# A change to a kernel

A Trainium2 kernel in Tile. Each change is traced through the code before it is run; then its result is given, and at the end why.

## The inputs

From the reference program:

~~~python
kernel_name = 'mk_macaron_d1_jaxref_r4_484ca6'
~~~

The reference program's inputs, by name, type and shape:

~~~text
L0_attn_x: float32 [32, 512, 256]
L0_attn_Wq: float32 [256, 256]
L0_attn_Wk: float32 [256, 256]
L0_attn_Wv: float32 [256, 256]
L0_attn_Wf: float32 [256, 256]
L0_attn_g_norm_w: float32 [64]
L0_attn_Wo: float32 [256, 256]
L0_ffn_m1: float32 [256, 64]
L0_ffn_m2: float32 [64, 16, 64]
L0_ffn_mb: float32 [16, 64]
L0_ffn_w1: float32 [256, 16, 64]
L0_ffn_w2: float32 [64, 16, 256]
L0_ffn_b2: float32 [256]
~~~

## The kernel

This version passes the check below. Parts that the changes do not touch are left out, as marked.

~~~python
from contextlib import ExitStack
import concourse.bass as bass
import concourse.tile as tile
from concourse import mybir
from concourse._compat import with_exitstack
F32 = mybir.dt.float32
F32R = mybir.dt.float32r
BF16 = mybir.dt.bfloat16
I32 = mybir.dt.int32
AF = mybir.ActivationFunctionType
ALU = mybir.AluOpType
AX = mybir.AxisListType
PSUM = bass.MemoryType.PSUM
P = 128
LN_EPS = 1e-5
NORM_EPS = 1e-5
ROUND = 1.5 * 2.0**14
ROUND2 = 1.5 * 2.0**24
BIG = 2.0**120
F_MAX = 2.0**36
E_MAX = 2.0**98
NLV = 7
SF = 0
SE = NLV + 1
NSLOT = NLV + 2
def _tables():
    import numpy as np
    i = np.arange(P)[:, None]
    t = np.arange(P)[None, :]
    cum = np.zeros((P, 4, P), np.float32)
    cum[:, 0] = i <= t
    cum[:, 1] = -1.0 * (i > t)
    cum[:, 2] = 1.0
    cum[:, 3] = -1.0
    fi, gi = i % 64, t % 64
    pick = np.where(fi == gi, 1.0, 0.0) - np.where(fi < gi, 1.0, 0.0)
    pick = np.where(fi == 63, np.where(gi == 63, 0.0, -1.0), pick)
    pick = np.where(i // 64 == t // 64, pick, 0.0) * BIG
    tri = np.zeros((P, NSLOT, P), np.float32)
    am = np.zeros((P, NLV + 1, P), np.float32)
    tri[:, SF] = i > t
    tri[:, SE] = i <= t
    am[:, 0] = (i == t) & (t % 2 == 0)
    for lv in range(1, NLV + 1):
        n = 1 << lv
        h = n // 2
        late = t % n >= h
        ref = t // n * n + (h if lv == 1 else h - 1)
        tri[:, lv] = np.where(late, (i > ref) & (i <= t), (i > t) & (i <= ref))
        am[:, lv] = late & (i // n == t // n) & ((i % n < h) | ((lv == 1) & (i == t)))
    return {
        "cum": cum,
        "causal": (i <= t).astype(np.float32),
        "pick": pick.astype(np.float32),
        "ident": np.eye(P, dtype=np.float32),
        "tri": tri,
        "am": am,
    }
def _late(ap, lv):
    names = "abc"[: len(ap.shape) - 1]
    outer = " ".join(names)
    h = 1 if lv == 0 else 1 << (lv - 1)
    v = ap.rearrange(f"{outer} (n u h) -> {outer} n u h", u=2, h=h)
    idx = tuple([slice(None)] * (len(names) + 1) + [0 if lv == 0 else 1])
    return v[idx]
@with_exitstack
def macaron_kernel(
    ctx: ExitStack,
    tc: tile.TileContext,
    x: bass.AP,
    wq: bass.AP,
    wk: bass.AP,
    wv: bass.AP,
    wf: bass.AP,
    g_norm_w: bass.AP,
    wo: bass.AP,
    m1: bass.AP,
    m2: bass.AP,
    mb: bass.AP,
    w1: bass.AP,
    w2: bass.AP,
    b2: bass.AP,
    cum_d: bass.AP,
    causal_d: bass.AP,
    pick_d: bass.AP,
    ident_d: bass.AP,
    tri_d: bass.AP,
    am_d: bass.AP,
    out: bass.AP,
):
    nc = tc.nc
    NB, T, DM = x.shape
    H, DK = 4, 64
    NP = H // 2
    NCH = T // P
    KC = DM // P
    D1, D2 = mb.shape
    FF = D1 * D2
    NFC = FF // P
    DL = m1.shape[1]
    TU = 2 * P
    NU = T // TU
    G = 512 // D2
    def bc(ap, axis, n):
        a = ap.unsqueeze(axis)
        shape = list(a.shape)
        shape[axis] = n
        return a.to_broadcast(shape)
    cp = ctx.enter_context(tc.tile_pool(name="const", bufs=1))
    fast = ctx.enter_context(ExitStack())
    def pool(stack, name, bufs=1, psum=False):
        if psum:
            return stack.enter_context(tc.tile_pool(name=name, bufs=bufs, space=PSUM))
        return stack.enter_context(tc.tile_pool(name=name, bufs=bufs))
    fp, sp, kp = (pool(fast, n) for n in ("ffn", "seq", "chunk"))
    ps_m, ps_f, ps_a, ps_s = (
        pool(fast, n, k, True) for n, k in (("ps_m", 2), ("ps_f", 2), ("ps_a", 3), ("ps_s", 1))
    )
    xs = {}
    def load_x(b):
        t = sp.tile([P, NCH, DM], F32, tag="x", name=f"x_{b}", bufs=4)
        nc.sync.dma_start(out=t, in_=x[b].rearrange("(c p) d -> p c d", p=P))
        xs[b] = t
    def split(name, shape, src_load, tag, pool, bufs=1):
        st = pool.tile(shape, F32, tag=tag, name=f"st_{name}", bufs=bufs)
        src_load(st)
        hl = cp.tile([shape[0], 2] + shape[1:], F32R, tag=name, name=f"{name}_hl")
        nc.scalar.copy(hl[:, 0], st)
        nc.vector.tensor_sub(hl[:, 1], st, hl[:, 0])
        return hl
    ident = cp.tile([P, P], F32, tag="ident", name="ident")
    nc.sync.dma_start(out=ident, in_=ident_d)
    load_x(0)
    m1_hl = split(
        "m1", [P, KC, 2, DL],
        lambda st: [
            nc.sync.dma_start(out=st[:, :, u, :], in_=m1.rearrange("(kc p) l -> p kc l", p=P))
            for u in range(2)
        ], "xT", fp, 3,
    )
    m2_st = fp.tile([P, FF], F32, tag="hT", name="m2_st", bufs=2)
    for u in range(2):
        nc.sync.dma_start(out=m2_st[u * DL : (u + 1) * DL], in_=m2.rearrange("l a b -> l (a b)"))
    m2_a = cp.tile([P, FF], F32R, tag="m2a", name="m2_a")
    nc.scalar.copy(m2_a, m2_st)
    m2_b = cp.tile([DL + 2, FF], F32R, tag="m2b", name="m2_b")
    nc.vector.tensor_sub(m2_b[0:DL], m2_st[0:DL], m2_a[0:DL])
    mb_st = fp.tile([DL + 2, FF], F32, tag="hT", name="mb_st", bufs=2)
    mb_hi = fp.tile([DL + 2, FF], F32R, tag="eqT", name="mb_hi", bufs=3)
    for r in range(2):
        nc.sync.dma_start(
            out=mb_st[DL + r : DL + r + 1], in_=mb.rearrange("a b -> (a b)").unsqueeze(0)
        )
    rows = slice(DL, DL + 2)
    nc.scalar.copy(mb_hi[rows], mb_st[rows])
    sel = cp.tile([DL + 2, 1], F32, tag="sel", name="sel")
    nc.sync.dma_start(out=sel[rows], in_=ident_d[1:3, 2:3])
    nc.vector.scalar_tensor_tensor(
        m2_b[rows], mb_st[rows], sel[rows], mb_hi[rows], ALU.mult, ALU.subtract
    )
    sgn = cp.tile([DL + 2, 1], F32, tag="sgn", name="sgn")
    nc.vector.tensor_scalar(sgn[rows], sel[rows], 2.0, -1.0, ALU.mult, ALU.add)
    nc.vector.tensor_scalar(m2_b[rows], m2_b[rows], sgn[rows], None, ALU.mult)
    pick_f = kp.tile([P, P], F32, tag="aw", name="pick_f", bufs=5)
    nc.scalar.dma_start(out=pick_f, in_=pick_d)
    pick = cp.tile([P, P], BF16, tag="pick", name="pick")
    nc.vector.tensor_copy(pick, pick_f)
    w1_hl = split(
        "w1", [P, KC, FF],
        lambda st: nc.scalar.dma_start(out=st, in_=w1.rearrange("(kc p) a b -> p kc (a b)", p=P)),
        "hT", fp, 2,
    )
    w2_v = w2.rearrange("b (c u) m -> u b c m", u=2)
    w2_hl = split(
        "w2", [P, NFC, DM],
        lambda st: [
            nc.scalar.dma_start(out=st[u * D2 : (u + 1) * D2], in_=w2_v[u]) for u in range(2)
        ], "hT", fp, 2,
    )
    hb2 = cp.tile([P, DM], F32, tag="hb2", name="hb2")
    nc.scalar.dma_start(out=hb2, in_=b2.unsqueeze(0).to_broadcast([P, DM]))
    nc.vector.tensor_scalar_mul(hb2, hb2, 0.5)
    def proj(w):
        return lambda st: nc.sync.dma_start(out=st, in_=w.rearrange("(kc p) e -> p kc e", p=P))
    wq_hl = split("wq", [P, KC, DM], proj(wq), "qT", sp)
    wk_hl = split("wk", [P, KC, DM], proj(wk), "kT", sp)
    def load_vf(st):
        nc.sync.dma_start(out=st[:, :, 0:DM], in_=wv.rearrange("(kc p) e -> p kc e", p=P))
        nc.sync.dma_start(out=st[:, :, DM:], in_=wf.rearrange("(kc p) e -> p kc e", p=P))
    wvf_hl = split("wvf", [P, KC, 2 * DM], load_vf, "v", sp)
    gw = cp.tile([P, 1], F32, tag="gw", name="gw")
    for u in range(2):
        nc.sync.dma_start(out=gw[u * DK : (u + 1) * DK], in_=g_norm_w.unsqueeze(1))
    def load_wo(st):
        nc.sync.dma_start(out=st, in_=wo.rearrange("(kc p) e -> p kc e", p=P))
        nc.vector.tensor_scalar(st, st, gw, None, ALU.mult)
    wo_hl = split("wo", [P, KC, DM], load_wo, "ktok", sp)
    cum_st = sp.tile([P, 4, P], F32, tag="L", name="cum_st")
    nc.sync.dma_start(out=cum_st, in_=cum_d)
    cum = cp.tile([P, 4, P], F32R, tag="cum", name="cum")
    nc.scalar.copy(cum, cum_st)
    causal = cp.tile([P, P], F32, tag="causal", name="causal")
    nc.sync.dma_start(out=causal, in_=causal_d)
    one = cp.tile([P, 1], F32, tag="one", name="one")
    nc.gpsimd.memset(one, 1.0)
    eighth = cp.tile([P, 2], F32, tag="eighth", name="eighth")
    nc.gpsimd.memset(eighth[:, 0:1], 0.125)
    nc.gpsimd.memset(eighth[:, 1:2], -0.125)
    nc.scalar.preload_act_table_set("natural_log_exp_and_others")
    run = cp.tile([P, 8], F32, tag="run", name="run")
    nc.gpsimd.memset(run, 0.0)
    eqs, lr2s = [], []
    for n in range(2):
        t = cp.tile([P, D1, D2], BF16, tag=f"eq{n}", name=f"eq{n}")
        nc.gpsimd.memset(t.rearrange("p g d -> p (g d)"), 1.0)
        eqs.append(t)
        t = cp.tile([DL + 2, TU], F32R, tag=f"lr2{n}", name=f"lr2{n}")
        nc.gpsimd.memset(t.bitcast(F32), 1.0)
        lr2s.append(t)
    st = ps_s.tile([P, 2, NP, 2, DK], F32, tag="st", name="st")
    nc.vector.memset(st.rearrange("p i a u m -> p (i a u m)"), 0.0)
    def inv_sqrt(pool, var, n, scale, eps, name):
        v = pool.tile([P, n], F32, tag="rs_v", name=f"rsv_{name}", bufs=2)
        nc.vector.tensor_scalar(v, var, scale, eps, ALU.mult, ALU.add)
        return newton(pool, v, n, name)
    def newton(pool, v, n, name):
        y = pool.tile([P, n], F32, tag="rs_y", name=f"rsy_{name}", bufs=2)
        a = pool.tile([P, n], F32, tag="rs_a", name=f"rsa_{name}", bufs=2)
        nc.scalar.activation(y, v, AF.Ln)
        nc.scalar.activation(y, y, AF.Exp, scale=-0.5)
        nc.vector.tensor_mul(a, y, y)
        nc.vector.scalar_tensor_tensor(a, a, -0.5, v, ALU.mult, ALU.mult)
        nc.vector.scalar_tensor_tensor(y, a, 1.5, y, ALU.add, ALU.mult)
        return y
    def norm(xt, pool, name):
        st = pool.tile([P, NCH, 6], F32, tag="ln_st", name=f"st_{name}", bufs=2)
        mv = pool.tile([P, NCH, 2], F32, tag="ln_mv", name=f"mv_{name}", bufs=2)
        for c in range(NCH):
            nc.vector.bn_stats(st[:, c, :], xt[:, c, :])
            nc.vector.bn_aggr(mv[:, c, :], st[:, c, :])
        return mv, inv_sqrt(pool, mv[:, :, 1], NCH, 1.0, LN_EPS, name)
    def norm_transposed(xt, mv, rstd, c0, hi, lo, psum, tag, name):
        pt = psum.tile([P, KC, 2, P], F32, tag=tag, name=f"pxT_{name}")
        for n in range(2):
            c = c0 + n
            xn = kp.tile([P, DM], F32, tag="xn", name=f"xn_{name}_{c}", bufs=2)
# ... lines 247 to 251 left out
        ptv = pt.rearrange("p k n t -> p k (n t)")
        nc.scalar.copy(hi, ptv)
        nc.vector.tensor_sub(lo, ptv, hi)
    def mm3(o, ws, xs_, first=True, last=True, **kw):
        n = len(ws)
        for i in range(n):
            (wh, wl), (xh, xl) = ws[i], xs_[i]
            for j, (a, b_) in enumerate(((wh, xh), (wh, xl), (wl, xh))):
                nc.tensor.matmul(
                    o, a, b_, start=(first and i == 0 and j == 0),
                    stop=(last and i == n - 1 and j == 2), **kw,
                )
    n_eq, n_lr = [0], [0]
    def ffn_a(unit):
        xt, name, u, lnorm = unit["x"], unit["name"], unit["u"], unit["norm"]
        if u == 0:
            lnorm.append(norm(xt, fp, name))
            yield 0
        mv, rstd = lnorm[0]
        c0 = u * 2
        nm = f"{name}_{u}"
        xT = fp.tile([P, 2, KC, TU], F32R, tag="xT", name=f"xT_{nm}", bufs=3)
        unit["xT"] = xT
        norm_transposed(xt, mv, rstd, c0, xT[:, 0], xT[:, 1], ps_m, "ps", nm)
        nc.gpsimd.tensor_add(xt[:, c0 : c0 + 2, :], xt[:, c0 : c0 + 2, :], bc(hb2, 1, 2))
        yield 440
        pl = ps_m.tile([P, TU], F32, tag="ps", name=f"pl_{nm}")
# ... lines 279 to 283 left out
        lr = fp.tile([P, TU], F32R, tag="lr", name=f"lr_{nm}", bufs=2)
# ... lines 285 to 290 left out
        eqT = fp.tile([P, NFC, TU], BF16, tag="eqT", name=f"eqT_{nm}", bufs=3)
        unit["eqT"] = eqT
        for n in range(2):
            eq = eqs[n_eq[0] % 2]
            n_eq[0] += 1
            for hf in range(FF // 512):
                pm = ps_m.tile([P, G, D2], F32, tag="ps", name=f"pm_{nm}_{n}_{hf}")
                pmf = pm.rearrange("p g d -> p (g d)")
                cols = slice(hf * 512, (hf + 1) * 512)
                tok = slice(n * P, (n + 1) * P)
                nc.tensor.matmul(pmf, lr[:, tok], m2_a[:, cols], start=True, stop=False)
                nc.tensor.matmul(pmf, lr2[:, tok], m2_b[:, cols], start=False, stop=True)
                mx = fp.tile([P, G], F32, tag="mx", name=f"mx_{nm}_{n}_{hf}", bufs=2)
                nc.vector.tensor_reduce(mx, pm, AX.X, ALU.max)
                nc.vector.tensor_tensor(
                    eq[:, hf * G : (hf + 1) * G, 0 : D2 - 1], pm[:, :, 0 : D2 - 1],
                    bc(mx, 2, D2 - 1), ALU.is_equal,
                )
                yield 432
            nc.sync.dma_start_transpose(
                out=eqT[:, :, n * P : (n + 1) * P], in_=eq.rearrange("p g d -> p (g d)")
            )
    def ffn_w1(unit):
        xT, eqT = unit["xT"], unit["eqT"]
        nm = f"{unit['name']}_{unit['u']}"
        hT = fp.tile([P, 2, NFC, TU], F32R, tag="hT", name=f"hT_{nm}", bufs=2)
        unit["hT"] = hT
        for f2 in range(0, NFC, 2):
            pd = ps_f.tile([P, 2, TU], F32, tag="ps", name=f"pd_{nm}_{f2}")
            for i in range(2):
                fc = f2 + i
                fcols = slice(fc * P, (fc + 1) * P)
                nc.tensor.matmul(pd[:, i, :], pick, eqT[:, fc, :], start=True, stop=False)
                mm3(
                    pd[:, i, :],
                    [(w1_hl[:, 0, kc, fcols], w1_hl[:, 1, kc, fcols]) for kc in range(KC)],
                    [(xT[:, 0, kc], xT[:, 1, kc]) for kc in range(KC)], first=False,
                )
            hi, lo = hT[:, 0, f2 : f2 + 2, :], hT[:, 1, f2 : f2 + 2, :]
            nc.scalar.activation(hi, pd, AF.Relu)
            nc.vector.scalar_tensor_tensor(lo, pd, 0.0, hi, ALU.max, ALU.subtract)
            yield 1530
    def ffn_w2(unit):
        xt, hT, c0 = unit["x"], unit["hT"], unit["u"] * 2
        nm = f"{unit['name']}_{unit['u']}"
        po = ps_f.tile([P, 2, DM], F32, tag="ps", name=f"po_{nm}")
# ... lines 337 to 343 left out
        nc.vector.scalar_tensor_tensor(
            xt[:, c0 : c0 + 2, :], po, 0.5, xt[:, c0 : c0 + 2, :], ALU.mult, ALU.add
        )
        if unit["last"]:
            b = unit["b"]
            nc.sync.dma_start(
                out=out[b].rearrange("(c p) d -> p c d", p=P)[:, c0 : c0 + 2, :],
                in_=xt[:, c0 : c0 + 2, :],
            )
    def project_out(xt, o, rs, name):
        o_v = o.rearrange("p c (h e) -> p (c h) e", e=DK)
        oT = sp.tile([P, 2, KC, T], F32R, tag="X", name=f"oT_{name}")
        for u in range(NU):
            hs = slice(u * 2 * H, (u + 1) * 2 * H)
            nc.vector.tensor_tensor(o_v[:, hs], o_v[:, hs], bc(rs[:, hs], 2, DK), ALU.mult)
            pt = ps_a.tile([P, KC, 2, P], F32, tag="ps", name=f"poT_{name}_{u}")
# ... lines 360 to 369 left out
        for u in range(NU):
            py = ps_a.tile([P, 2, DM], F32, tag="ps", name=f"py_{name}_{u}")
# ... lines 372 to 381 left out
    def attention(b):
# ... lines 383 to 385 left out
        X = sp.tile([P, 2, KC, T], F32R, tag="X", name=f"X_{b}")
# ... lines 387 to 392 left out
        kT = sp.tile([P, NP, T], F32, tag="kT", name=f"kT_{b}")
        qT = sp.tile([P, NP, T], F32, tag="qT", name=f"qT_{b}")
        v = sp.tile([P, NCH, DM], F32, tag="v", name=f"v_{b}")
        L = sp.tile([P, NCH, DM], F32, tag="L", name=f"L_{b}")
        sums = sp.tile([P, 8], F32, tag="sums", name=f"sums_{b}", bufs=2)
        n_sum = NCH
        def project(w_hl, is_q, pr):
            cols = slice(pr * P, (pr + 1) * P)
            pp = ps_a.tile([P, T], F32, tag="ps", name=f"pqk_{b}_{pr}_{is_q}")
# ... lines 402 to 405 left out
            sg = sp.tile([P, T], F32, tag="sg", name=f"sg_{b}_{pr}_{is_q}", bufs=1)
# ... lines 407 to 409 left out
            if is_q:
                nc.vector.scalar_tensor_tensor(
                    qT[:, pr, :], pp, DK**-0.5, sg, ALU.mult, ALU.mult
                )
            else:
                nc.vector.tensor_mul(kT[:, pr, :], pp, sg)
        for c in range(NCH):
            pvf = ps_a.tile([P, 2 * DM], F32, tag="ps", name=f"pvf_{b}_{c}")
# ... lines 418 to 422 left out
            nc.scalar.activation(
                L[:, c, :], pvf[:, DM:], AF.Exp, scale=-1.0, accum_out=sums[:, c : c + 1]
            )
            nc.scalar.copy(v[:, c, :], pvf[:, 0:DM])
            yield 1300
        for pr in range(NP):
            project(wk_hl, False, pr)
            yield 1300
        for pr in range(NP):
# ... lines 432 to 434 left out
        Lhl = sp.tile([P, 2, NCH, DM], F32R, tag="X", name=f"Lhl_{b}")
# ... lines 436 to 443 left out
        ktok = sp.tile([P, NCH, DM], F32, tag="ktok", name=f"ktok_{b}")
        for c2 in range(0, NCH, 2):
            pk = ps_a.tile([P, 2, DM], F32, tag="ps", name=f"pk_{b}_{c2}")
# ... lines 447 to 454 left out
        ep = sp.tile([P, NCH, DM], F32, tag="ep", name=f"ep_{b}")
        sd = sp.tile([P, NCH, DM], F32, tag="sd", name=f"sd_{b}")
# ... lines 457 to 459 left out
        ):
            pc = ps_a.tile([P, 2, DM], F32, tag="ps", name=f"pc_{b}_{len(terms[0])}")
# ... lines 462 to 469 left out
            hl = sp.tile([P, 2, 2, DM], F32, tag="t1", name=f"hl_{b}_{len(terms[0])}")
# ... lines 471 to 473 left out
            for d, sign in ((e, -0.125), (g, 0.125)):
                t = sp.tile([P, 2, DM], F32, tag="sg", name=f"el_{b}_{len(terms[0])}_{sign}")
# ... lines 476 to 485 left out
        o = sp.tile([P, NCH, DM], F32, tag="t1", name=f"o_{b}")
        lsum = sp.tile([P, NCH, H], F32, tag="lsum", name=f"lsum_{b}", bufs=2)
        sts = [None]
        for c in range(NCH - 1):
# ... lines 490 to 498 left out
            t = kp.tile([P, 2, NP, P], F32, tag="sts", name=f"sts_{b}_{c}", bufs=2)
# ... lines 500 to 502 left out
        def block(c):
# ... lines 504 to 520 left out
            def token_pairs(k_, q_, name):
                res = []
                for u in range(2):
                    r = slice(u * DK, (u + 1) * DK)
                    pp = ps_a.tile([P, NP, P], F32, tag="ps", name=f"p{name}_{nm}_{u}")
# ... lines 526 to 529 left out
                    m = kp.tile([P, NP, P], F32, tag="aw", name=f"{name}_{nm}_{u}", bufs=5)
# ... lines 531 to 534 left out
            psd = ps_a.tile([P, NP, P], F32, tag="ps", name=f"psd_{nm}")
            for pr in range(NP):
                nc.tensor.transpose(psd[:, pr, :], sd[:, c, pr * P : (pr + 1) * P], ident)
            sdT = kp.tile([P, NP, P], F32, tag="sdT", name=f"sdT_{nm}", bufs=2)
            nc.scalar.copy(sdT, psd)
            yield 1090
            px = ps_a.tile([P, DM], F32, tag="ps", name=f"px_{nm}")
            by_pairs(px, a, sd, qT[:, :, tok], 0)
            p = kp.tile([P, H, DK], F32, tag="p", name=f"p_{nm}", bufs=2)
            pf = p.rearrange("p h m -> p (h m)")
            nc.vector.tensor_mul(pf, px, ep[:, c, :])
            nmx = kp.tile([P, H], F32, tag="nmx", name=f"nmx_{nm}", bufs=2)
# ... lines 547 to 554 left out
            ppT = ps_a.tile([P, NP, P], F32, tag="ps", name=f"ppT_{nm}")
            for pr in range(NP):
                nc.tensor.transpose(ppT[:, pr, :], pf[:, pr * P : (pr + 1) * P], ident)
            pT = kp.tile([P, NP, P], F32, tag="pT", name=f"pT_{nm}", bufs=2)
# ... lines 559 to 562 left out
            po = ps_a.tile([P, DM], F32, tag="ps", name=f"poa_{nm}")
# ... lines 564 to 566 left out
        live = [block(c) for c in range(NCH)]
        order = [live[0]]
# ... lines 569 to 579 left out
        sq = sp.tile([P, NCH, DM], F32, tag="ep", name=f"sq_{b}")
        nc.gpsimd.tensor_mul(sq, o, o)
        ss = sp.tile([P, NCH * H], F32, tag="ss", name=f"ss_{b}", bufs=2)
# ... lines 583 to 586 left out
        l2 = sp.tile([P, NCH * H], F32, tag="l2", name=f"l2_{b}", bufs=2)
# ... lines 588 to 592 left out
    def attention_any(xt):
        mv, rstd = norm(xt, sp, "any")
        X = sp.tile([P, 2, KC, T], F32R, tag="X", name="X")
        for u in range(NU):
            tok = slice(u * TU, (u + 1) * TU)
            norm_transposed(
                xt, mv, rstd, 2 * u, X[:, 0, :, tok], X[:, 1, :, tok], ps_a, "ps", f"any{u}"
            )
        kT = sp.tile([P, NP, T], F32, tag="kT", name="kT")
        for pr in range(NP):
            cols = slice(pr * P, (pr + 1) * P)
            for w_hl in (wq_hl, wk_hl):
                pp = ps_a.tile([P, 512], F32, tag="ps", name="pqk")
# ... lines 606 to 609 left out
                sg = sp.tile([P, T], F32, tag="sg", name="sg")
                nc.scalar.activation(sg, pp, AF.Exp, scale=-1.0)
                nc.vector.tensor_scalar_add(sg, sg, 1.0)
                nc.vector.reciprocal(sg, sg)
                if w_hl is wk_hl:
                    nc.vector.tensor_mul(kT[:, pr, :], pp, sg)
                    continue
                for u in range(2):
                    r = slice(u * DK, (u + 1) * DK)
# ... lines 619 to 623 left out
        v = sp.tile([P, NCH, DM], F32, tag="v", name="v")
        g8 = sp.tile([P, NCH, DM], F32, tag="g8", name="g8")
        s = sp.tile([P, NCH, DM], F32, tag="s", name="s")
        for c in range(NCH):
            pvf = ps_a.tile([P, 512], F32, tag="ps", name="pvf")
# ... lines 629 to 639 left out
        nc.scalar.activation(s, g8, AF.Exp, scale=0.125)
        nc.vector.tensor_scalar(s, s, -1.0, 1.0, ALU.mult, ALU.add)
        sT = sp.tile([P, NP, T], F32, tag="sT", name=f"sT", bufs=1)
        k = sp.tile([P, NCH, DM], F32, tag="k", name=f"k", bufs=1)
        for pr in range(NP):
            pt = ps_a.tile([P, 512], F32, tag="ps", name=f"psT_{pr}")
# ... lines 646 to 650 left out
        for c2 in range(0, NCH - 1, 2):
            pk = ps_a.tile([P, 2, DM], F32, tag="ps", name=f"pk_{c2}")
# ... lines 653 to 659 left out
        o = sp.tile([P, NCH, DM], F32, tag="o", name=f"o", bufs=1)
        hk = hv = None
        for c in range(NCH):
            tok = slice(c * P, (c + 1) * P)
            first_c, last_c = c == 0, c == NCH - 1
            nm = c
            d = kp.tile([P, NSLOT * DM + P], F32, tag="d", name=f"d_{nm}", bufs=1)
            for s0 in range(0, NSLOT, 2):
                pd = ps_a.tile([P, 512], F32, tag="ps", name=f"pdl_{nm}_{s0}")
                n = min(2, NSLOT - s0)
                for i in range(n):
                    nc.tensor.matmul(
                        pd[:, i * DM : (i + 1) * DM], tri[:, s0 + i, :], g8[:, c, :],
                        start=True, stop=True,
                    )
                w = n * DM
                if n == 1:
                    for h in range(H):
                        u, pr = h % 2, h // 2
                        nc.tensor.matmul(
                            pd[u * DK : (u + 1) * DK, w + pr * DK : w + (pr + 1) * DK],
                            ones, g8[:, c, h * DK : (h + 1) * DK], start=True, stop=True,
                        )
                    w += P
# ... lines 684 to 688 left out
            dT = kp.tile([P, NP, NLV + 1, P], F32, tag="dT", name=f"dT_{nm}", bufs=1)
            for pr in range(NP):
                for hf in range(2):
                    pd = ps_a.tile([P, 512], F32, tag="ps", name=f"pdT_{nm}_{pr}_{hf}")
                    nc.tensor.matmul(
                        pd, g8[:, c, pr * P : (pr + 1) * P],
                        tri[:, 1 + 4 * hf : 5 + 4 * hf, :].rearrange("p s t -> p (s t)"),
                        start=True, stop=True,
                    )
                    nc.scalar.activation(
# ... lines 699 to 701 left out
            sd = kp.tile([P, NLV + 1, DM], F32, tag="sd", name=f"sd_{nm}", bufs=1)
            nc.gpsimd.tensor_mul(sd, dd[:, 0 : NLV + 1, :], bc(s[:, c, :], 1, NLV + 1))
            sdT = kp.tile([P, NP, NLV, P], F32, tag="sdT", name=f"sdT_{nm}", bufs=1)
            nc.gpsimd.tensor_mul(sdT, dT[:, :, 0:NLV, :], bc(sT[:, :, tok], 2, NLV))
            pa = ps_a.tile([P, H, P], F32, tag="ps", name=f"pa_{nm}")
            for pr in range(NP):
                nc.tensor.matmul(
                    pa[:, 2 * pr : 2 * pr + 2, :], kT[:, pr, tok], q_bd[:, pr, c, :, :],
                    start=True, stop=True,
                )
            for l0 in range(0, NLV + 1, 2):
                a = kp.tile([P, 2, H, P], F32, tag="a", name=f"a_{nm}_{l0}", bufs=2)
# ... lines 714 to 716 left out
                px = ps_a.tile([P, 2, DM], F32, tag="ps", name=f"px_{nm}_{l0}")
                for h in range(H):
                    hc = slice(h * DK, (h + 1) * DK)
                    if l0 == 0:
                        nc.tensor.matmul(
                            px[:, 0, hc], a[:, 0, h, :], s[:, c, hc], start=True, stop=False
                        )
                        nc.tensor.matmul(
                            px[:, 0, hc], a[:, 1, h, :], sd[:, 1, hc], start=False, stop=True
                        )
                        if not first_c:
                            nc.tensor.matmul(
                                px[:, 1, hc], q_bd[:, h // 2, c, h % 2, :], hk[:, h // 2, :],
                                start=True, stop=True,
                            )
                    else:
                        for i in range(2):
                            nc.tensor.matmul(
                                px[:, i, hc], a[:, i, h, :], sd[:, l0 + i, hc],
                                start=True, stop=True,
                            )
                if l0 == 0:
                    nc.scalar.copy(dd[:, 1, :], px[:, 0, :])
                    if not first_c:
                        nc.vector.tensor_mul(dd[:, SE, :], dd[:, SE, :], px[:, 1, :])
                else:
                    nc.vector.tensor_mul(dd[:, l0 : l0 + 2, :], dd[:, l0 : l0 + 2, :], px)
            n = 3 if first_c else 4
            nc.gpsimd.tensor_add(dd[:, 1 : 1 + n, :], dd[:, 1 : 1 + n, :], dd[:, 5 : 5 + n, :])
            nc.gpsimd.tensor_add(dd[:, 1:3, :], dd[:, 1:3, :], dd[:, 3:5, :])
            p = kp.tile([P, H, DK], F32, tag="p", name=f"p_{nm}", bufs=2)
            pf = p.rearrange("p h m -> p (h m)")
            nc.gpsimd.tensor_add(pf, dd[:, 1, :], dd[:, 2, :])
            mx = kp.tile([P, H], F32, tag="amx", name=f"amx_{nm}", bufs=2)
            nc.vector.tensor_reduce(mx, p, AX.X, ALU.max)
            nc.vector.tensor_tensor(p, p, bc(mx, 2, DK), ALU.subtract)
            nc.scalar.activation(pf, pf, AF.Exp)
            sm = kp.tile([P, H], F32, tag="asm", name=f"asm_{nm}", bufs=2)
            nc.vector.tensor_reduce(sm, p, AX.X, ALU.add)
            nc.vector.reciprocal(sm, sm)
            nc.vector.tensor_tensor(p, p, bc(sm, 2, DK), ALU.mult)
            ppT = ps_a.tile([P, NP, P], F32, tag="ps", name=f"ppT_{nm}")
            for pr in range(NP):
                nc.tensor.transpose(ppT[:, pr, :], pf[:, pr * P : (pr + 1) * P], ident)
            pT = kp.tile([P, NP, P], F32, tag="pT", name=f"pT_{nm}", bufs=1)
            nc.scalar.copy(pT, ppT)
            end = kp.tile([P, NP], F32, tag="end", name=f"end_{nm}", bufs=2)
            nc.vector.tensor_copy(end, dT[:, :, NLV, P - 1])
            nc.vector.tensor_mul(dT[:, :, 1:, :], dT[:, :, 1:, :], bc(pT, 2, NLV))
            pat = p_at[c % 2]
            for l0 in range(0, NLV + 1, 4):
                pw = ps_r.tile([P, H, 4, P // 2], F32, tag="pw", name=f"pw_{nm}_{l0}")
                for lv in range(l0, l0 + 4):
                    h_lv = 1 if lv == 0 else 1 << (lv - 1)
                    for pr in range(NP):
                        for u in range(2):
                            r = slice(u * DK, (u + 1) * DK)
                            lhsT = sT[r, pr, tok] if lv == 0 else sdT[r, pr, lv - 1, :]
                            rhs = dT[r, pr, lv - 1, :] if lv > 1 else pT[r, pr, :]
                            nc.tensor.matmul(
                                pw[:, 2 * u + pr, lv - l0, :].rearrange(
                                    "p (n h) -> p n h", h=h_lv
                                ),
                                lhsT, _late(rhs, lv), start=True, stop=True,
                            )
                    nc.vector.copy_predicated(
# ... lines 783 to 786 left out
            po = ps_a.tile([P, DM], F32, tag="ps", name=f"poa_{nm}")
            for pr in range(NP):
                if not first_c:
                    nc.tensor.matmul(
                        po[:, pr * P : (pr + 1) * P], dT[:, pr, NLV, :], hv[:, pr, :],
                        start=True, stop=False,
                    )
                for u in range(2):
                    hc = slice((2 * pr + u) * DK, (2 * pr + u + 1) * DK)
                    nc.tensor.matmul(
                        po[:, hc], pat[:, 2 * u + pr, :], v[:, c, hc],
                        start=first_c, stop=(first_c or u == 1),
                    )
            nc.scalar.copy(o[:, c, :], po)
            if not last_c:
                pu = ps_a.tile([P, 4, DK], F32, tag="ps", name=f"pu_{nm}")
                for h in range(H):
                    hc = slice(h * DK, (h + 1) * DK)
                    r = slice((h % 2) * DK, (h % 2 + 1) * DK)
                    nc.tensor.matmul(
                        pu[r, h // 2, :], k[:, c, hc], sd[:, SF, hc], start=True, stop=True
                    )
                    nc.tensor.matmul(
                        pu[r, 2 + h // 2, :], sd[:, SF, hc], v[:, c, hc], start=True, stop=True
                    )
                hk_n = kp.tile([P, NP, DK], F32, tag="hk", name=f"hk_{nm}", bufs=2)
                hv_n = hv_bd[c % len(hv_bd)]
                if first_c:
                    nc.vector.tensor_copy(hk_n, pu[:, 0:2, :])
                else:
                    nc.vector.tensor_mul(hk_n, hk, d_end.rearrange("p (a m) -> p a m", a=NP))
                    nc.vector.tensor_add(hk_n, hk_n, pu[:, 0:2, :])
                for u in range(2):
                    r = slice(u * DK, (u + 1) * DK)
                    if first_c:
                        nc.vector.tensor_copy(hv_n[r, :, r], pu[r, 2:4, :])
                        continue
                    for pr in range(NP):
                        nc.vector.scalar_tensor_tensor(
                            hv_n[r, pr, r], hv[r, pr, r], end[r, pr : pr + 1],
                            pu[r, 2 + pr, :], ALU.mult, ALU.add,
                        )
                hk, hv = hk_n, hv_n
        ss = sp.tile([P, NCH * H], F32, tag="ss", name="ss")
        sq = sp.tile([P, NCH, DM], F32, tag="s", name="sq")
        nc.gpsimd.tensor_mul(sq, o, o)
        nc.vector.tensor_reduce(
            ss, sq.rearrange("p c (h e) -> p (c h) e", e=DK), AX.X, ALU.add
        )
        for _ in project_out(xt, o, inv_sqrt(sp, ss, NCH * H, 1.0 / DK, NORM_EPS, "o"), "any"):
            pass
    def units(name, b, last):
        lnorm = []
        return [
            {"x": xs[b], "b": b, "name": f"{name}{b}", "u": u, "norm": lnorm, "last": last}
            for u in range(NU)
        ]
    def chain(*gens):
        for g in gens:
            yield from g
    def merge(*streams):
        live = [[0.0, total, g] for total, g in streams if total]
        while live:
            s_ = min(live, key=lambda z: z[0] / z[1])
            r_ = next(s_[2], None)
            if r_ is None:
                live.remove(s_)
            else:
                s_[0] += r_ + 1.0
    A_COST = 440 + 650 + 4 * 432
    B_COST = 4 * 1530 + 2 * 2620
    ATT_COST = 36000
    pend = []
    def ffn_b(unit):
        g1 = ffn_w1(unit)
        g2 = ffn_w2(pend.pop(0)) if pend else iter(())
        for i in range(4):
            yield next(g1)
            if i % 2 == 1:
                r_ = next(g2, None)
                if r_ is not None:
                    yield r_
        for r_ in chain(g1, g2):
            yield r_
        pend.append(unit)
    def flush_b():
        while pend:
            yield from ffn_w2(pend.pop(0))
    def run_a(us):
        for u in us:
            yield from ffn_a(u)
    def run_b(us, flush):
        for u in us:
            yield from ffn_b(u)
        if flush:
            yield from flush_b()
    def ffn_stream(parts):
        for ub, ua in parts:
            live = []
            if ub:
                live.append([0.0, B_COST * len(ub), run_b(ub, False)])
            if ua:
                live.append([0.0, A_COST * len(ua), run_a(ua)])
            while live:
                s_ = min(live, key=lambda z: z[0] / z[1])
                r_ = next(s_[2], None)
                if r_ is None:
                    live.remove(s_)
                else:
                    s_[0] += r_ + 1.0
                    yield r_
    if NB > 1:
        load_x(1)
    fu = {0: units("f", 0, False)}
    for _ in run_a(fu[0]):
        pass
    if NB > 1:
        fu[1] = units("f", 1, False)
    for _ in ffn_stream([(fu[0], fu.get(1))]):
        pass
    for _ in flush_b():
        pass
    for b in range(NB):
        parts = []
        n = 0
        gu = units("g", b - 1, True) if b > 0 else None
        if b + 2 < NB:
            load_x(b + 2)
            fu[b + 2] = units("f", b + 2, False)
        parts.append((fu.get(b + 1), gu))
        parts.append((gu, fu.get(b + 2)))
        cost = sum(B_COST * len(u or ()) + A_COST * len(a or ()) for u, a in parts)
        merge((ATT_COST, attention(b)), (cost, ffn_stream(parts)))
        if pend and not pend[0]["last"]:
            for _ in flush_b():
                pass
    for _ in flush_b():
        pass
    gu = units("g", NB - 1, True)
    for _ in run_a(gu):
        pass
    for _ in run_b(gu, True):
        pass
    over = sp.tile([P, 8], F32, tag="sums", name="over", bufs=2)
    nc.vector.tensor_scalar(over[:, 0:NCH], run[:, 0:NCH], F_MAX, None, ALU.is_gt)
    nc.vector.tensor_scalar(over[:, NCH:], run[:, NCH:], E_MAX, None, ALU.is_gt)
    any_ = cp.tile([P, 1], F32, tag="any", name="any_")
    nc.vector.tensor_reduce(any_, over, AX.X, ALU.add)
    pn = ps_a.tile([1, 1], F32, tag="ps", name="pn")
    nc.tensor.matmul(pn, any_, one, start=True, stop=True)
    again = cp.tile([1, 1], I32, tag="again", name="again")
    nc.vector.tensor_copy(again, pn)
    fast.close()
    redo = nc.values_load(
        again[0:1, 0:1], min_val=0, max_val=8 * P
    )
    with tc.If(redo > 0), ExitStack() as slow:
        rp = pool(slow, "redo")
        tri = rp.tile([P, NSLOT, P], F32, tag="tri", name="tri")
        nc.sync.dma_start(out=tri, in_=tri_d)
        am = rp.tile([P, NLV + 1, P], F32, tag="am", name="am")
        nc.sync.dma_start(out=am, in_=am_d)
        ones = rp.tile([P, DK], F32, tag="ones", name="ones")
        nc.gpsimd.memset(ones, 1.0)
        q_bd = rp.tile([P, NP, NCH, 2, P], F32, tag="qbd", name="q_bd")
        nc.gpsimd.memset(q_bd.rearrange("p a c u t -> p (a c u t)"), 0.0)
        p_at, hv_bd = [], []
        for n in range(2):
            t = rp.tile([P, H, P], F32, tag=f"pat{n}", name=f"p_at{n}")
            nc.gpsimd.memset(t.rearrange("p h t -> p (h t)"), 0.0)
            p_at.append(t)
        for n in range(3):
            t = rp.tile([P, NP, P], F32, tag=f"hvbd{n}", name=f"hv_bd{n}")
            nc.gpsimd.memset(t.rearrange("p h t -> p (h t)"), 0.0)
            hv_bd.append(t)
        with tc.For_i(0, NB) as b:
            xt = rp.tile([P, NCH, DM], F32, tag="x", name="x_any")
            def rows_of(ap):
                return ap[bass.ds(b, 1)].rearrange("o (c p) d -> p (o c) d", p=P)
            nc.sync.dma_start(out=xt, in_=rows_of(x))
            def ffn_any(name):
                nonlocal fp, kp, ps_m, ps_f
                lnorm = []
                with ExitStack() as stack:
                    fp, kp = pool(stack, f"{name}_f"), pool(stack, f"{name}_k")
                    ps_m, ps_f = (pool(stack, f"{name}_{i}", 2, True) for i in "mf")
                    for u in range(NU):
                        unit = {"x": xt, "name": name, "u": u, "norm": lnorm, "last": False}
                        for g in (ffn_a(unit), ffn_w1(unit), ffn_w2(unit)):
                            for _ in g:
                                pass
            ffn_any("any_f")
            with ExitStack() as stack:
                sp, kp = pool(stack, "any_s"), pool(stack, "any_c")
                ps_a, ps_r = pool(stack, "any_a", 3, True), pool(stack, "any_r", 1, True)
                attention_any(xt)
            ffn_any("any_g")
            nc.sync.dma_start(out=rows_of(out), in_=xt)
_INS = [
    "L0_attn_x", "L0_attn_Wq", "L0_attn_Wk", "L0_attn_Wv", "L0_attn_Wf", "L0_attn_g_norm_w",
    "L0_attn_Wo", "L0_ffn_m1", "L0_ffn_m2", "L0_ffn_mb", "L0_ffn_w1", "L0_ffn_w2", "L0_ffn_b2",
]
def kernel(**inputs):
    import numpy as np
    import concourse.bacc as bacc
    from concourse.bass_utils import run_bass_kernel_spmd
    nc = bacc.Bacc("TRN2", target_bir_lowering=False, num_devices=1)
    arrays, args = {}, []
    named = [(name, inputs[name]) for name in _INS] + list(_tables().items())
    for name, a in named:
        a = np.ascontiguousarray(a)
        arrays[f"in_{name}_dram"] = a
        dt = mybir.dt.from_np(a.dtype)
        args.append(nc.dram_tensor(f"in_{name}_dram", a.shape, dt, kind="ExternalInput").ap())
    shape = arrays["in_L0_attn_x_dram"].shape
    args.append(nc.dram_tensor("out_0_dram", shape, F32, kind="ExternalOutput").ap())
    with tile.TileContext(nc) as tc:
        macaron_kernel(tc, *args)
    r = run_bass_kernel_spmd(nc, [arrays], core_ids=[0])
    return r.results[0]["out_0_dram"]
~~~

## The check

Each version is built for the chip and then run in the instruction-level simulator with its race detector on. The run must end, and the outputs must be finite and agree with the reference within bounds. A version can fail by a data race, a semaphore race, a deadlock, NaN or inf, wrong values, a read of memory that it has not written, or a refusal by the build. The simulator fills memory that was never written with NaN and refuses most reads of bytes that still belong to an earlier tile. Tile gives a tile its slot at its first write; tiles of one tag take their slots in the order in which the code first writes them, while other ready work may be reordered; a deadlock over slots is found when the kernel is built.

## Change 1, to the kernel above

~~~diff
--- before.py
+++ after.py
@@ -63,6 +63,164 @@
     v = ap.rearrange(f"{outer} (n u h) -> {outer} n u h", u=2, h=h)
     idx = tuple([slice(None)] * (len(names) + 1) + [0 if lv == 0 else 1])
     return v[idx]
+class _Engine:
+    def __init__(self, plan, name, real):
+        self.plan, self.name, self.real = plan, name, real
+    def __getattr__(self, method):
+        def record(*args, **kw):
+            self.plan.record(self.name, method, getattr(self.real, method), args, kw)
+        return record
+class Plan:
+    LATENCY = 70.0
+    DMA_LATENCY = 2000.0
+    def __init__(self, nc):
+        self.ops = []
+        self.preds = []
+        self.rank = []
+        self.touched = {}
+        self.users = {}
+        self.slots = {}
+        self.at = None
+        for name in ("tensor", "vector", "scalar", "gpsimd", "sync"):
+            setattr(self, name, _Engine(self, name, getattr(nc, name)))
+    @staticmethod
+    def free_range(ap):
+        dims = list(ap.ap)
+        row = dims[0][0]
+        first = ap.offset % row if row else ap.offset
+        return first, first + sum(abs(s) * (n - 1) for s, n in dims[1:])
+    @staticmethod
+    def width(ap):
+        n = 1
+        for k in list(ap.shape)[1:]:
+            n *= k
+        return n
+    def cost(self, engine, method, out, ins, kw, accum):
+        if engine == "sync":
+            return 60.0
+        if method in ("memset", "preload_act_table_set"):
+            return 200.0
+        n = max(self.width(a) for a in [out, *ins] if a is not None)
+        in_psum = any(a.space == PSUM for a in [out, *ins])
+        ptrs = sum(self.width(a) == 1 for a in ins) + accum
+        if engine == "tensor":
+            k = self.width(out)
+            if method == "transpose":
+                return 110.0
+            if out.dtype == F32 and ins[0].dtype == F32:
+                if list(out.shape)[0] > 64:
+                    return max(212.0, k * 4 / 2.4 + 5)
+                return k * 4 / 4.8 + 25
+            return max(100.0 if ins[0].dtype == F32R else 56.0, k / 2.4 + 2.5)
+        if engine == "vector":
+            if method in ("tensor_copy", "tensor_scalar", "tensor_scalar_mul") and not in_psum:
+                return n / 1.92 + 50 + 50 * ptrs
+            return n / 0.96 + 68
+        if engine == "scalar":
+            return n / 1.2 + (51 if in_psum else 93) + 93 * ptrs
+        if method == "tensor_scalar":
+            return n * 0.85 + 100
+        return n * 2.1 + 90
+    def record(self, engine, method, call, args, kw):
+        i = len(self.ops)
+        is_ap = lambda a: isinstance(a, bass.AP)
+        aps = [a for a in args if is_ap(a)] + [a for k, a in kw.items() if k != "out" and is_ap(a)]
+        outs, ins = [], []
+        if "out" in kw:
+            outs.append(kw["out"])
+            ins = aps
+        elif aps:
+            outs.append(aps[0])
+            ins = aps[1:]
+        accum = kw.get("accum_out")
+        if accum is not None:
+            outs.append(accum)
+            ins = [a for a in ins if a is not accum]
+        preds = set()
+        for ap, writes in [(a, False) for a in ins] + [(a, True) for a in outs]:
+            if ap.space not in (PSUM, bass.MemoryType.SB):
+                continue
+            t = ap.tensor.name
+            lo, hi = (0, 1 << 30) if ap.space == PSUM else self.free_range(ap)
+            if t not in self.touched:
+                self.touched[t] = []
+                self.users[t] = set()
+                meta = ap.tensor
+                self.slots.setdefault((meta.tag, meta.tag_meta.bufs), []).append((t, i))
+            kept = []
+            for lo2, hi2, w2, j in self.touched[t]:
+                if (writes or w2) and lo <= hi2 and lo2 <= hi:
+                    preds.add(j)
+                    if writes and lo <= lo2 and hi2 <= hi:
+                        continue
+                kept.append((lo2, hi2, w2, j))
+            kept.append((lo, hi, writes, i))
+            self.touched[t] = kept
+            self.users[t].add(i)
+        preds.discard(i)
+        dur = self.cost(engine, method, outs[0] if outs else None, ins, kw, accum is not None)
+        self.ops.append((engine, call, args, kw, dur))
+        self.preds.append(preds)
+        self.rank.append(i)
+    def order(self):
+        import heapq
+        n = len(self.ops)
+        for (_, bufs), tiles in self.slots.items():
+            for (old, _), (_, i) in zip(tiles, tiles[bufs:]):
+                self.preds[i] |= self.users[old] - {i}
+        succ = [[] for _ in range(n)]
+        left = [len(p) for p in self.preds]
+        for i, p in enumerate(self.preds):
+            for j in p:
+                succ[j].append(i)
+        names = ["tensor", "vector", "scalar", "gpsimd", "sync"]
+        idx = {e: k for k, e in enumerate(names)}
+        clock = [0.0] * len(names)
+        avail = [[] for _ in names]
+        future = [[] for _ in names]
+        ready = [0.0] * n
+        start = [0.0] * n
+        for i in range(n):
+            if not left[i]:
+                heapq.heappush(future[idx[self.ops[i][0]]], (0.0, self.rank[i], i))
+        done = 0
+        while done < n:
+            best, at = None, None
+            for k in range(len(names)):
+                if avail[k]:
+                    s = clock[k]
+                elif future[k]:
+                    s = max(clock[k], future[k][0][0])
+                else:
+                    continue
+                if at is None or s < at:
+                    best, at = k, s
+            if best is None:
+                stuck = [i for i in range(n) if left[i]]
+                raise ValueError(f"no order: {[self.ops[i][2][:1] for i in stuck[:3]]}")
+            k = best
+            while future[k] and future[k][0][0] <= at:
+                _, r, i = heapq.heappop(future[k])
+                heapq.heappush(avail[k], (r, i))
+            _, i = heapq.heappop(avail[k])
+            start[i] = at
+            dur = self.ops[i][4]
+            clock[k] = at + dur
+            end = at + dur + (self.DMA_LATENCY if k == 4 else 0)
+            for j in succ[i]:
+                kj = idx[self.ops[j][0]]
+                ready[j] = max(ready[j], end + (0.0 if kj == k and k != 4 else self.LATENCY))
+                left[j] -= 1
+                if not left[j]:
+                    heapq.heappush(future[kj], (ready[j], self.rank[j], j))
+            done += 1
+        self.start = start
+        return sorted(range(n), key=lambda i: (start[i], i))
+    def issue(self, tc):
+        with tc.manual_schedule():
+            for i in self.order():
+                _, call, args, kw, _ = self.ops[i]
+                call(*args, **kw)
 @with_exitstack
 def macaron_kernel(
     ctx: ExitStack,
@@ -88,7 +246,7 @@
     am_d: bass.AP,
     out: bass.AP,
 ):
-    nc = tc.nc
+    nc = plan = Plan(tc.nc)
     NB, T, DM = x.shape
     H, DK = 4, 64
     NP = H // 2
@@ -936,6 +1094,8 @@
     nc.tensor.matmul(pn, any_, one, start=True, stop=True)
     again = cp.tile([1, 1], I32, tag="again", name="again")
     nc.vector.tensor_copy(again, pn)
+    plan.issue(tc)
+    nc = tc.nc
     fast.close()
     redo = nc.values_load(
         again[0:1, 0:1], min_val=0, max_val=8 * P
~~~

### Trace

1. Hunks in order.
 - Hunk 1 adds `_Engine` and `Plan`: every `nc.<engine>.<method>` call is stored, predecessors are derived from SBUF/PSUM ranges and tag slots, an order is simulated, and the calls are replayed under `tc.manual_schedule()`.
 - Hunk 2 makes `nc = plan = Plan(tc.nc)`, so all calls of the fast part are recorded.
 - Hunk 3 replays before `fast.close()` and rebinds `nc = tc.nc`. No tile shape, tag, pool or buffer count changes.

2. Name rebinding. Do the closures (`split`, `norm`, `ffn_a`, ...) see the right `nc`? They read `nc` from the enclosing function's cell. Until hunk 3 the cell holds the plan; afterwards it holds the real object. `nc.values_load` and the slow path (`attention_any`, `ffn_any`) run after the rebind, so `values_load`, which `Plan` lacks, is never asked of it. `plan.issue(tc)` precedes `fast.close()`, so the recorded tiles' pools are still open at replay.

3. Engines. Printed fast-path calls use `tensor`, `vector`, `scalar`, `gpsimd` and `sync`, the five names that `__init__` sets. `record` returns `None`; no printed caller uses a result. The calls within the `m1` and `w2` lambdas only build lists of those `None` values.

4. Operand parsing, first trips by hand.
 - `nc.sync.dma_start(out=ident, in_=ident_d)`: `out` is in `kw`, so `outs=[ident]`, `ins=[ident_d]`; DRAM is skipped by `if ap.space not in (PSUM, ...SB)`.
 - `nc.scalar.preload_act_table_set("...")`: no operands; `cost` returns 200 before the `max` over an empty list.
 - `nc.gpsimd.memset(one, 1.0)`: `outs=[one]`.
 - `nc.scalar.activation(L..., accum_out=sums[...])`: the accumulator moves from `ins` to `outs`.
 - `nc.vector.tensor_scalar(m2_b[rows], m2_b[rows], sgn[rows], None, ...)`: the pointer scalar is among `ins`, so its producer is a predecessor.

 Whole tiles are passed bare (`ident`, `st`, `pm`); the parser needs them to be `bass.AP`. The code calls `.rearrange`, `.unsqueeze` and slices on them as on access patterns; nothing printed contradicts this.

5. Ranges. `free_range` takes `row = dims[0][0]` and `offset % row`. For `xt[:, 2:4, :]` with NCH=4, DM=256, row is 1024 and the range 512..1023. For `m2_b[64:66]` (DL=64 taken from the `DL + 2` layout), offset is 64 rows, the remainder 0, and the range the whole row: partition bounds are ignored, which only adds edges. A step-0 broadcast contributes 0, correctly.

6. Does pruning lose an edge? A write that covers an older entry drops it, but `preds.add(j)` comes first, so later accesses reach the old one through the writer. A strided write spanning gaps drops entries it does not touch, yet the edge to them was added too. An in-place operation adds its own read, then prunes it at the write; `preds.discard(i)` removes the self edge. RAW, WAR and WAW per tensor therefore hold.

7. PSUM. The range is `0, 1 << 30`, so every write to a PSUM tile is ordered with every other access of it. For `pm`: `start=True` matmul, then `start=False`, then the two DVE reads, in that order. The page on PSUM says a `first_mm` matmul clears a whole bank's bits over its quadrants; as writes to one tile keep recorded order, group order inside a bank is unchanged. `st`, memset once and then accumulated across chunks, is held in order by the same rule.

8. DRAM carries no edges. Inputs are only read in the fast part, and `out[b]` slices are written once each; the slow path's later `out` store is outside the plan. The store's source `xt[:, c0:c0+2, :]` is recorded as a read, so slot reuse of tag `x` waits for it.

9. Slots. `self.slots` is keyed by `(meta.tag, meta.tag_meta.bufs)`; tile k depends on all users of tile k-bufs. Take tag `hT`, bufs 2: `m2_st`, `mb_st`, `st_w1`, ...; `st_w1` waits for the users of `m2_st`, which are the DMA, the scalar copy and the subtraction. Right. For bufs 1, `X_b`, `Lhl_b`, `oT_b` chain likewise.

10. Suspicion: pools that share a tag and a count. `ps_m` and `ps_f` both use tag `ps` with 2 buffers; `ps_a` uses 3. If `meta.tag` is the bare string, the two pools share one list. For m1, m2, f1, m3, m3 would wait for m2's users instead of m1's, and could be placed ahead of the last read of m1, leaving a slot request that no earlier instruction releases. If the tag carries its pool, the lists are separate and step 9 holds. The printed lines do not show what `meta.tag` holds; similarly for `rs_v` in `fp` and `sp`. This stays an open risk, not a proven fault.

11. Is the simulated order topological? Each successor's `ready` is at least `end`, `start` is at least `ready`, and every printed cost is positive, so `sorted` by `(start, i)` puts predecessors first. On one engine the clock only advances. With every slot edge also in that order, an engine never issues an instruction whose wait is fed by something behind it on the same queue. `order` raises only on a cycle.

12. Can two tiles of one tag swap? With bufs 2, tile 4 may be first written before tile 3 if tile 2 ends early. At that moment tile 2's users are all issued and its slot is free, while tile 3 waits for tile 1. Slots are taken from a free pool at first write, so each finds one.

13. Synchronisation. The plan's order is not used as completion: the replayed calls go through the real engines inside Tile, which tracks dependencies and makes the semaphores. The modelled costs may be wrong without harm. The DMA page says that two DMAs on one queue are not ordered; the tile dependencies cover `eqT` written by `dma_start_transpose` and read by the matmul on `pick`. Transposes stay on `sync` only, one stream.

14. Left out in part: `attention`, `attention_any`, `block`, `by_pairs`, `ffn_a`, `ffn_w2`, `norm_transposed`, `project`, `project_out`, `token_pairs`. They could matter by using an engine name that the plan lacks, among other ways; the printed tile names carry batch, unit and chunk.

15. Weighing. The values depend on the recorded dependencies, which steps 5 to 7 find complete; legality of operands is untouched since the calls are identical. The riskiest new access is the first write of a reused PSUM slot, closed by `self.preds[i] |= self.users[old] - {i}` provided that the key separates pools. Should it not, a slot deadlock at build would be met first. The forecast is a pass, with deadlock as the runner-up.

Verdict before the run: it passes the check (chance of passing: 66 in 100).

### Result

The version deadlocked.

~~~text
DeadlockException: Deadlock detected!
Tile mv_f2_288 (needed by I-7142, InstBNStatsAggregate from kernel.py::223) is waiting for a slot of tag 'ln_mv' of pool 'ffn' (bufs=2); all of that tag's slots are held by mv_f0_119, mv_f1_156.
If the tiles on a line above must be live at the same time, raise bufs= for their tag or give some of them another tag.
  line 1163, in kernel: with tile.TileContext(nc) as tc:
~~~

## Trying a fix

The message says that a `bn_aggr` of `mv_f2_288` needs a slot of `ln_mv` in pool `ffn` while `mv_f0_119` and `mv_f1_156` hold both. In `norm`, the four `bn_aggr` calls write the disjoint ranges `mv[:, c, :]`, so `record` puts no edge between them. The change's line `self.preds[i] |= self.users[old] - {i}` gates only the recorded first access, c=0. The writes for c above 0 wait only for their statistics and can be replayed first, thereby asking for the slot ungated. A repair must put every access of a reused tile behind its gated first one; doing this in `order` covers all tags. Step 10's shared-list risk remains beside it: `ps_m`/`ps_f` and the norm tags in `fp`/`sp` have equal names and counts, so their tags are separated too.

~~~diff
--- before.py
+++ after.py
@@ -167,6 +167,8 @@
         n = len(self.ops)
         for (_, bufs), tiles in self.slots.items():
-            for (old, _), (_, i) in zip(tiles, tiles[bufs:]):
+            for (old, _), (new, i) in zip(tiles, tiles[bufs:]):
                 self.preds[i] |= self.users[old] - {i}
+                for j in self.users[new] - {i}:
+                    self.preds[j].add(i)
         succ = [[] for _ in range(n)]
         left = [len(p) for p in self.preds]
@@ -379,10 +381,10 @@
     nc.vector.memset(st.rearrange("p i a u m -> p (i a u m)"), 0.0)
     def inv_sqrt(pool, var, n, scale, eps, name):
-        v = pool.tile([P, n], F32, tag="rs_v", name=f"rsv_{name}", bufs=2)
+        v = pool.tile([P, n], F32, tag=f"rs_v{pool is fp}", name=f"rsv_{name}", bufs=2)
         nc.vector.tensor_scalar(v, var, scale, eps, ALU.mult, ALU.add)
         return newton(pool, v, n, name)
     def newton(pool, v, n, name):
-        y = pool.tile([P, n], F32, tag="rs_y", name=f"rsy_{name}", bufs=2)
-        a = pool.tile([P, n], F32, tag="rs_a", name=f"rsa_{name}", bufs=2)
+        y = pool.tile([P, n], F32, tag=f"rs_y{pool is fp}", name=f"rsy_{name}", bufs=2)
+        a = pool.tile([P, n], F32, tag=f"rs_a{pool is fp}", name=f"rsa_{name}", bufs=2)
         nc.scalar.activation(y, v, AF.Ln)
         nc.scalar.activation(y, y, AF.Exp, scale=-0.5)
@@ -392,6 +394,6 @@
         return y
     def norm(xt, pool, name):
-        st = pool.tile([P, NCH, 6], F32, tag="ln_st", name=f"st_{name}", bufs=2)
-        mv = pool.tile([P, NCH, 2], F32, tag="ln_mv", name=f"mv_{name}", bufs=2)
+        st = pool.tile([P, NCH, 6], F32, tag=f"ln_st{pool is fp}", name=f"st_{name}", bufs=2)
+        mv = pool.tile([P, NCH, 2], F32, tag=f"ln_mv{pool is fp}", name=f"mv_{name}", bufs=2)
         for c in range(NCH):
             nc.vector.bn_stats(st[:, c, :], xt[:, c, :])
@@ -475,5 +477,5 @@
         unit["hT"] = hT
         for f2 in range(0, NFC, 2):
-            pd = ps_f.tile([P, 2, TU], F32, tag="ps", name=f"pd_{nm}_{f2}")
+            pd = ps_f.tile([P, 2, TU], F32, tag="pf", name=f"pd_{nm}_{f2}")
             for i in range(2):
                 fc = f2 + i
@@ -492,5 +494,5 @@
         xt, hT, c0 = unit["x"], unit["hT"], unit["u"] * 2
         nm = f"{unit['name']}_{unit['u']}"
-        po = ps_f.tile([P, 2, DM], F32, tag="ps", name=f"po_{nm}")
+        po = ps_f.tile([P, 2, DM], F32, tag="pf", name=f"po_{nm}")
         for n in range(2):
             tok = slice(n * P, (n + 1) * P)
~~~

Every access of a reused tile now follows its first recorded access, which follows all users of the tile `bufs` places earlier, so the `bn_aggr` calls cannot overtake the gate. Slot counts and PSUM totals stay: each renamed tag replaces the old one in its pool. The new edges could close a cycle where an interleaved block needs a later tile early, or a left-out line could still use the old tag in `ps_f`. Both seem less likely than a pass. Chance of passing: 77 in 100.

The patched version passed the check.

The run confirms that the slot edges and the new tag names together pass; it was not run on a chip. It does not test the renames alone or show that a shared list was at fault. The patch cures the fault but adds more order than needed: "must put every access" overstates it, as only an access without a predecessor inside the tile needs an edge. Later `mv` writes are now held behind the c=0 write, where a wait for the users of the old tile would be enough.

## Why change 1 failed

The rule is that a tile takes its slot at the first write issued, not at the first one recorded. It comes from the stated check. Any write that no other access of its tile precedes in the dependency graph can be that first write, so each such write needs the wait for the old tile's users, directly or through another access.

Before the change there was no second ordering to get this wrong. Tile itself scheduled the calls and gave out the slots, and whichever write of a tile came first was the one that waited for a slot. The change fixes the order beforehand, under its own slot edges.

On a chip. The build stops while the instructions are being ordered, so no program exists and nothing reaches a chip.

The trace in hindsight. Step 9 went wrong: "tile k depends on all users of tile k-bufs". Only the first recorded instruction of tile k gets that edge; another access has it only where it depends on that instruction. The step worked through `hT` staging tiles, whose partition slices count as overlapping, and never a tile filled in slices that are disjoint along the free axis; `self.slots...append((t, i))` sits under `if t not in self.touched`. It also counted one DMA among the users of `m2_st`; the loop over `u` issues two.

Step 11 rested on "every slot edge", and step 12 on tile 2's users being "all issued" at tile 4's first write; both fail for a non-first chunk. Step 15 looked for the greatest risk in a reused PSUM slot. There the single range orders every access after the first write, so one gate is enough; the open case was an SBUF tile filled in disjoint slices. Step 5 had worked out how free ranges are computed, but did not carry this to slots.

Step 10 feared a key shared between pools. The patched version keeps the key but renames the tags that would collide, so its pass does not settle whether the key was shared. The step's example was wrong all the same: if m3 waits for m2's users, m2's slot is free when m3 is first written.

To carry over. When code reorders instructions and adds its own slot-reuse edges, check that the edge reaches every access that can become a tile's first write. A tile written in disjoint slices has several, unless a dependency orders those writes.
